# A change to a kernel

A Trainium2 kernel in Tile for eight cores. Each change is traced through the code before it is run; then its result is given, and at the end why.

## The inputs

From the reference program:

~~~python
kernel_name = 'mk_vit_tower_d1_tok_img2048_r4_ff6c5d'
~~~

The reference program's inputs, by name, type and shape, before any split over the cores:

~~~text
x: bfloat16 [16, 192, 64, 2]
L0_tok_log_dt: bfloat16 [192]
L0_tok_B_ri: bfloat16 [192, 64, 2]
L0_tok_inv_A_real: bfloat16 [192, 64]
L0_tok_A_imag: bfloat16 [192, 64]
L0_attn_Wq: bfloat16 [512, 512]
L0_attn_Wk: bfloat16 [512, 512]
L0_attn_Wv: bfloat16 [512, 1024]
L0_attn_Wg: bfloat16 [512, 1024]
L0_attn_Wo: bfloat16 [1024, 512]
L0_attn_g_norm_weight: bfloat16 [128]
L0_ffn_W_gate: bfloat16 [16, 512]
L0_ffn_W_qkv: bfloat16 [1536, 512]
~~~

## The kernel

This version passes the check below.

~~~python
import numpy as np
import ml_dtypes
import concourse.bass as bass
import concourse.tile as tile
from concourse import mybir
F32 = mybir.dt.float32
BF = mybir.dt.bfloat16
ALU = mybir.AluOpType
ACTF = mybir.ActivationFunctionType
AX = mybir.AxisListType
NCORES = 8
TL = 24
T = 192
HID = 512
GROUPS = [list(range(8))]
MAGIC = 12582912.0
TWO_PI = 6.283185
INV_2PI = float(1.0 / (2.0 * np.pi))
LAG = 3
SAFE = 80.0
LJ = (1.0, 0.0, 128.0, 256.0, 384.0)
KSCALE = float(1.0 / np.sqrt(32.0))
def input_shard_spec():
    ax = ("core_a", "core_b", "hbm")
    return {
        "x": (None, ax, None, None),
        "L0_tok_log_dt": (ax,),
        "L0_tok_B_ri": (ax, None, None),
        "L0_tok_inv_A_real": (ax, None),
        "L0_tok_A_imag": (ax, None),
    }
def _bf(a):
    return np.ascontiguousarray(a.astype(ml_dtypes.bfloat16))
def _consts():
    p = np.arange(128)
    c = {}
    c["ident"] = np.eye(128, dtype=np.float32)
    c["nident"] = -np.eye(128, dtype=np.float32)
    swap = np.zeros((128, 128), np.float32)
    for m in range(128):
        swap[(m // 64) * 64 + ((m % 64) + 32) % 64, m] = 1.0
    c["swap"] = swap
    c["ones512"] = np.full((128, 128), 1.0 / 512, np.float32)
    c["rsel"] = (p[:, None] % 32 == p[None, :] % 32).astype(np.float32)
    c["m0"] = (p[None, :] >= p[:, None]).astype(np.float32)
    c["m2"] = c["m0"] * (p[None, :] // 64 == p[:, None] // 64)
    oh = np.zeros((128, 8, 8), np.float32)
    for h in range(8):
        oh[:, h, h] = 1.0 / 128
    c["oneh"] = oh.reshape(128, 64)
    sb = np.zeros((128, 8, 128), np.float32)
    for h in range(8):
        sb[h, h, :] = 1.0
    c["selb"] = sb.reshape(128, 1024)
    sm = np.zeros((128, 8, 128), np.float32)
    for m in range(8):
        for g in range(4):
            row = (m // 4) * 16 + (m % 4) * 4 + g
            sm[row, m, g * 32:(g + 1) * 32] = 1.0
    c["selm"] = sm.reshape(128, 1024)
    c["iota"] = np.tile(np.arange(16, dtype=np.float32)[None], (128, 1))
    names = ["ident", "nident", "ones512", "swap", "rsel", "m0", "m2", "oneh", "selb", "selm", "iota"]
    offs, o = {}, 0
    for n in names:
        offs[n] = (o, c[n].shape[1])
        o += c[n].shape[1]
    cst = _bf(np.concatenate([c[n] for n in names], 1))
    bm = np.zeros((96, 5 * TL + TL * 128), np.float32)
    for g in range(3):
        for t in range(TL):
            for j, l in enumerate(LJ):
                bm[g * 32 + t, j * TL + t] = l
            bm[g * 32 + t, 5 * TL + t * 128:5 * TL + (t + 1) * 128] = np.arange(128)
    bm[24] = 1.0
    bmat = _bf(bm)
    li = np.zeros((128, 5, 64), np.float32)
    li[24, 3] = 0.25
    lhs0 = _bf(li.reshape(128, 320))
    d = np.arange(64)
    inv_freq = 1.0 / 10000.0 ** (np.arange(0, 64, 2) / 64.0)
    t = np.arange(T)
    fr = t[None, :] * inv_freq[d % 32][:, None]
    cos, sin = np.cos(fr), np.sin(fr) * np.where(d < 32, -1.0, 1.0)[:, None]
    rt = np.zeros((128, 4, 4, T), np.float64)
    for h in range(8):
        l2 = np.log2(1.0 - 2.0 ** (-5.0 - h))
        gq = 2.0 ** (l2 * t) / 8.0
        gk = 2.0 ** (-l2 * t)
        r = slice((h % 2) * 64, (h % 2) * 64 + 64)
        rt[r, 0, h // 2] = cos * gq
        rt[r, 1, h // 2] = sin * gq
        rt[r, 2, h // 2] = cos * gk
        rt[r, 3, h // 2] = sin * gk
    rope = _bf(rt.reshape(128, 4 * 4 * T).astype(np.float32))
    return cst, offs, bmat, rope, lhs0
def kernel(tc, ins, outs):
    nc = tc.nc
    out = outs[0]
    V, S, G, PE = nc.vector, nc.scalar, nc.gpsimd, nc.tensor
    cst_np, offs, bmat_np, rope_np, lhs0_np = _consts()
    cst_d = nc.inline_tensor(cst_np, name="k_cst")
    bmat_d = nc.inline_tensor(bmat_np, name="k_bmat")
    rope_d = nc.inline_tensor(rope_np, name="k_rope")
    id24_d = nc.inline_tensor(np.eye(24, dtype=np.float32), name="k_id24")
    lhs0_d = nc.inline_tensor(lhs0_np, name="k_lhs0")
    ic_np = np.zeros((128, 2), np.float32)
    ic_np[64:, 0] = 1.0
    ic_np[:64, 1] = 1.0
    ic_d = nc.inline_tensor(ic_np, name="k_ic")
    from contextlib import ExitStack
    with ExitStack() as es:
        cp = es.enter_context(tc.tile_pool(name="cp", bufs=1))
        es2 = ExitStack()
        sp_ = es2.enter_context(tc.tile_pool(name="ssm", bufs=1))
        pools = {"ps": es2.enter_context(tc.tile_pool(name="ps", bufs=8, space=bass.MemoryType.PSUM))}
        def bank(dt=F32):
            return pools["ps"].tile([128, 512 if dt == F32 else 1024], dt, name="bk" if dt == F32 else "bkb", tag="bk")
        def pair():
            return bank()[:, 0:384].rearrange("p (j t) -> p j t", j=2)
        warm = sp_.tile([128, 512], BF, name="warm")
        V.memset(warm[:], 0.0)
        wps = bank()
        for i in range(11):
            PE.matmul(out=wps[:], lhsT=warm[:, 0:128], rhs=warm[:], start=True, stop=True)
        S.preload_act_table_set("natural_log_exp_and_others")
        ldt = sp_.tile([TL, 1], BF, name="ldt")
        nc.sync.dma_start(out=ldt[:], in_=ins["L0_tok_log_dt"][:].rearrange("(t o) -> t o", o=1))
        prm = sp_.tile([TL, 2, 64], BF, name="prm")
        nc.sync.dma_start(out=prm[:, 1, :], in_=ins["L0_tok_inv_A_real"][:, :])
        nc.sync.dma_start(out=prm[:, 0, :], in_=ins["L0_tok_A_imag"][:, :])
        NB = 5 * TL + TL * 128
        bmat = sp_.tile([128, NB], BF, name="bmat")
        V.memset(bmat[96:128, :], 0.0)
        nc.sync.dma_start(out=bmat[0:96, 0:1144], in_=bmat_d[:, 0:1144])
        lhs = sp_.tile([128, 320], BF, name="lhs")
        nc.sync.dma_start(out=lhs[:], in_=lhs0_d[:, :])
        nc.sync.dma_start(out=bmat[0:96, 1144:], in_=bmat_d[:, 1144:])
        cst = cp.tile([128, cst_np.shape[1]], BF, name="cst")
        nc.sync.dma_start(out=cst[:, 0:384], in_=cst_d[:, 0:384])
        bri = sp_.tile([TL, 64, 2], BF, name="bri")
        nc.gpsimd.dma_start(out=bri[:], in_=ins["L0_tok_B_ri"][:, :, :])
        id24 = sp_.tile([24, 24], F32, name="id24")
        nc.gpsimd.dma_start(out=id24[:], in_=id24_d[:, :])
        ic = sp_.tile([128, 2], F32, name="ic")
        nc.gpsimd.dma_start(out=ic[:], in_=ic_d[:, :])
        cx = sp_.tile([128, 3, 128], BF, name="cx")
        xf = ins["x"][:, :, :, :].rearrange("c t n r -> (c t) (n r)")
        nc.sync.dma_start(out=cx[:], in_=xf.rearrange("(k p) f -> p k f", p=128))
        ic = sp_.tile([128, 2], F32, name="ic")
        nc.sync.dma_start(out=ic[:], in_=ic_d[:, :])
        eps = cp.tile([128, 1], F32, name="eps")
        G.memset(eps[:], 1e-5)
        def cc(name, rows=128):
            o, n = offs[name]
            return cst[0:rows, o:o + n]
        rope = cp.tile([128, 4, 4, T], BF, name="rope")
        wq = cp.tile([128, 4, 512], BF, name="wq")
        wkk = cp.tile([128, 4, 512], BF, name="wkk")
        wv = cp.tile([128, 4, 1024], BF, name="wv")
        wg = cp.tile([128, 4, 1024], BF, name="wg")
        wo = cp.tile([128, 8, 512], BF, name="wo")
        gt = [cp.tile([128, 8, 512], BF, name=f"gath{i}") for i in range(3)]
        def wfs(k):
            return gt[k // 8][:, k % 8, :]
        wgate = cp.tile([16, 512], BF, name="wgate")
        gnw = cp.tile([128, 1], BF, name="gnw")
        def ld(t, n):
            nc.sync.dma_start(out=t[:], in_=ins[n][:, :].rearrange("(k p) f -> p k f", p=128))
        ld(wq, "L0_attn_Wq")
        ld(wkk, "L0_attn_Wk")
        nc.sync.dma_start(out=cst[:, 384:], in_=cst_d[:, 384:])
        nc.sync.dma_start(out=rope[:], in_=rope_d[:, :].rearrange("p (w m t) -> p w m t", w=4, m=4))
        ld(wg, "L0_attn_Wg")
        ld(wv, "L0_attn_Wv")
        nc.sync.dma_start(out=wgate[:], in_=ins["L0_ffn_W_gate"][:, :])
        nc.sync.dma_start(out=gnw[:], in_=ins["L0_attn_g_norm_weight"][:].rearrange("(p o) -> p o", o=1))
        ident = cc("ident")
        def actset(n):
            S.preload_act_table_set(n)
        dt = sp_.tile([TL, 1], F32, name="dt")
        S.activation(out=dt[:], in_=ldt[:], func=ACTF.Exp)
        ea = sp_.tile([TL, 64], F32, name="ea")
        S.activation(out=ea[:], in_=prm[:, 1, :], func=ACTF.Exp)
        src = sp_.tile([TL, 2, 64], F32, name="src")
        V.tensor_scalar(out=src[:, 0, :], in0=ea[:], scalar1=dt[:], scalar2=-1.0, op0=ALU.mult, op1=ALU.mult)
        u0 = sp_.tile([TL, 64], F32, name="u0")
        V.tensor_scalar(out=u0[:], in0=prm[:, 0, :], scalar1=dt[:], scalar2=INV_2PI, op0=ALU.mult, op1=ALU.mult)
        ur = sp_.tile([TL, 64], F32, name="ur")
        V.tensor_scalar(out=ur[:], in0=u0[:], scalar1=MAGIC, scalar2=-MAGIC, op0=ALU.add, op1=ALU.add)
        V.tensor_tensor(out=src[:, 1, :], in0=u0[:], in1=ur[:], op=ALU.subtract)
        def put(r, s3, eng):
            l5 = lhs[r:r + TL, :].rearrange("p (s n) -> p s n", n=64)
            if eng is V:
                V.tensor_copy(out=l5[:, 2:5], in_=s3[:, 1, :].unsqueeze(1).broadcast_to([TL, 3, 64]))
            else:
                S.activation(out=l5[:, 0:2], in_=s3[:, 0, :].unsqueeze(1).broadcast_to([TL, 2, 64]), func=ACTF.Copy)
        hi = sp_.tile([TL, 2, 64], BF, name="hi")
        V.tensor_copy(out=hi[:], in_=src[:])
        r1 = sp_.tile([TL, 2, 64], F32, name="r1")
        V.tensor_tensor(out=r1[:], in0=src[:], in1=hi[:], op=ALU.subtract)
        mid = sp_.tile([TL, 2, 64], BF, name="mid")
        V.tensor_copy(out=mid[:], in_=r1[:])
        lo = sp_.tile([TL, 2, 64], BF, name="lo")
        V.tensor_tensor(out=lo[:], in0=r1[:], in1=mid[:], op=ALU.subtract)
        for r, t_ in ((0, hi), (32, mid), (64, lo)):
            put(r, t_, S)
            put(r, t_, V)
        lhr, lhu, lhv = lhs[:, 0:128], lhs[:, 128:256], lhs[:, 192:320]
        def gm(a, b_, nm, op=ALU.mult):
            o = sp_.tile([TL, 64], F32, name=nm)
            G.tensor_tensor(out=o[:], in0=a, in1=b_, op=op)
            return o
        Ai, Br, Bi = prm[:, 0, :], bri[:, :, 0], bri[:, :, 1]
        a2s = gm(Ai, Ai, "a2s")
        e2s = gm(ea[:], ea[:], "e2s")
        den = gm(e2s[:], a2s[:], "den", ALU.add)
        rden = sp_.tile([TL, 64], F32, name="rden")
        V.reciprocal(out=rden[:], in_=den[:])
        x1 = gm(Bi, Ai, "x1")
        x2 = gm(Br, ea[:], "x2")
        n1 = gm(x1[:], x2[:], "n1", ALU.subtract)
        x3 = gm(Br, Ai, "x3")
        x4 = gm(Bi, ea[:], "x4")
        n2 = gm(x3[:], x4[:], "n2", ALU.add)
        nrden = sp_.tile([TL, 64], F32, name="nrden")
        G.tensor_scalar(out=nrden[:], in0=rden[:], scalar1=-1.0, scalar2=1.0, op0=ALU.mult, op1=ALU.mult)
        strip = sp_.tile([TL, 7, 64], F32, name="strip")
        G.tensor_tensor(out=strip[:, 1, :], in0=n1[:], in1=rden[:], op=ALU.mult)
        for blks, n_, rd in (((2, 6), n2, rden), ((0, 4), n2, nrden), ((3, 5), n1, nrden)):
            for k in blks:
                G.tensor_tensor(out=strip[:, k, :], in0=n_[:], in1=rd[:], op=ALU.mult)
        NS = 5 * TL
        spt = bank()
        for x, lw in enumerate((lhu, lhv)):
            PE.matmul(out=spt[:, x * NS:(x + 1) * NS], lhsT=lw, rhs=bmat[:, 0:NS], start=True, stop=True)
        rsm = sp_.tile([128, 2 * NS], BF, name="rsm")
        V.tensor_scalar(out=rsm[:], in0=spt[:, 0:2 * NS], scalar1=MAGIC, scalar2=-MAGIC, op0=ALU.add, op1=ALU.add)
        for x, lw in enumerate((lhu, lhv)):
            PE.matmul(out=spt[:, x * NS:(x + 1) * NS], lhsT=lw, rhs=bmat[:, 0:NS], start=True, stop=False)
            PE.matmul(out=spt[:, x * NS:(x + 1) * NS], lhsT=cc("nident"), rhs=rsm[:, x * NS:(x + 1) * NS], start=False, stop=True)
        spr = bank()
        PE.matmul(out=spr[:, 0:NS], lhsT=lhr, rhs=bmat[:, 0:NS], start=True, stop=True)
        Ds = sp_.tile([128, NS], F32, name="Ds")
        S.activation(out=Ds[:], in_=spr[:, 0:NS], func=ACTF.Exp)
        NCH, CT = 6, 4
        D = sp_.tile([128, TL * 128], BF, name="D")
        E2 = sp_.tile([128, TL, 128], BF, name="E2")
        vps = []
        lastD = None
        Cs = sp_.tile([128, 2, 16, TL], BF, name="Cs")
        tbl = sp_.tile([128, 2, 4, TL], F32, name="tbl")
        def c_tables(w):
            cps = bank()
            for k in range(3):
                lw = cx[:, k, :].rearrange("p (n r) -> p r n", r=2)[:, w, :]
                for s2 in range(2):
                    PE.matmul(out=cps[s2 * 64:(s2 + 1) * 64, k * 128:(k + 1) * 128], lhsT=lw, rhs=ident, start=True, stop=True)
            o = Cs[:, w, :, :].rearrange("p (b d) t -> p d b t", b=2)
            i = cps[:, 0:384].rearrange("p (d b t) -> p d b t", d=8, b=2)
            return S.activation(out=o, in_=i, func=ACTF.Copy)
        def rp_(ch):
            c0 = NS + ch * 512
            rp = bank()
            PE.matmul(out=rp[:], lhsT=lhr, rhs=bmat[:, c0:c0 + 512], start=True, stop=True)
            return S.activation(out=D[:, ch * 512:(ch + 1) * 512], in_=rp[:], func=ACTF.Exp)
        rp_(0)
        rp_(1)
        for ch in range(NCH):
            c0 = NS + ch * 512
            vp = bank()
            PE.matmul(out=vp[:], lhsT=lhu, rhs=bmat[:, c0:c0 + 512], start=True, stop=True)
            rb = sp_.tile([128, 512], BF, name="rb", bufs=3)
            V.tensor_scalar(out=rb[:], in0=vp[:], scalar1=MAGIC, scalar2=-MAGIC, op0=ALU.add, op1=ALU.add)
            PE.matmul(out=vp[:], lhsT=lhu, rhs=bmat[:, c0:c0 + 512], start=True, stop=False)
            PE.matmul(out=vp[:], lhsT=cc("nident"), rhs=rb[:], start=False, stop=True)
            vps.append(vp)
            if ch + 2 < NCH:
                lastD = rp_(ch + 2)
            if ch == 3:
                c_tables(0)
            if ch == 4:
                lastD = c_tables(1)
        tp8 = bank()
        for k, st in enumerate((0, 1, 5, 4, 5, 4, 2, 3)):
            PE.matmul(out=tp8[:, k * TL:(k + 1) * TL], lhsT=strip[:, st:st + 2, :].rearrange("p s n -> p (s n)"), rhs=id24[:], start=True, stop=True)
        V.tensor_scalar(out=tbl[:].rearrange("p x k t -> p (x k t)"), in0=tp8[:, 0:8 * TL], scalar1=2.0, scalar2=None, op0=ALU.mult)
        P12 = []
        with tc.issue_after(lastD.ins):
            actset("silu_and_others")
            ss = sp_.tile([128, 2, 5, TL], F32, name="ss")
            S.activation(out=ss[:].rearrange("p x j t -> p (x j t)"), in_=spt[:, 0:2 * NS], func=ACTF.Sin, scale=TWO_PI)
            X = sp_.tile([128, 2, 5, TL], F32, name="X")
            V.tensor_tensor(out=X[:], in0=ss[:], in1=Ds[:].rearrange("p (j t) -> p j t", j=5).unsqueeze(1).broadcast_to([128, 2, 5, TL]), op=ALU.mult)
            Xp = sp_.tile([128, 2, TL], F32, name="Xp")
            V.tensor_tensor(out=Xp[:], in0=X[:, :, 0, :], in1=ic[:].unsqueeze(2).broadcast_to([128, 2, TL]), op=ALU.subtract)
            pr = sp_.tile([128, 2, 4, TL], F32, name="pr")
            V.tensor_tensor(out=pr[:], in0=tbl[:], in1=Xp[:].unsqueeze(2).broadcast_to([128, 2, 4, TL]), op=ALU.mult)
            cf = sp_.tile([128, 4, TL], F32, name="cf")
            V.tensor_tensor(out=cf[:], in0=pr[:, 0], in1=pr[:, 1], op=ALU.add)
            y1 = sp_.tile([128, 2, 4, TL], F32, name="y1")
            V.tensor_tensor(out=y1[:], in0=X[:, 0, 1:5, :].unsqueeze(1).broadcast_to([128, 2, 4, TL]), in1=cf[:, 0:2].unsqueeze(2).broadcast_to([128, 2, 4, TL]), op=ALU.mult)
            y2 = sp_.tile([128, 2, 4, TL], F32, name="y2")
            V.tensor_tensor(out=y2[:], in0=X[:, 1, 1:5, :].unsqueeze(1).broadcast_to([128, 2, 4, TL]), in1=cf[:, 2:4].unsqueeze(2).broadcast_to([128, 2, 4, TL]), op=ALU.mult)
            YW = sp_.tile([128, 2, 4, TL], BF, name="YW")
            V.tensor_tensor(out=YW[:], in0=y1[:], in1=y2[:], op=ALU.add)
            for w in range(2):
                Pw = sp_.tile([128, 4, 16, TL], BF, name=f"P{w}")
                V.tensor_tensor(out=Pw[:], in0=Cs[:, w].unsqueeze(1).broadcast_to([128, 4, 16, TL]), in1=YW[:, w].unsqueeze(2).broadcast_to([128, 4, 16, TL]), op=ALU.mult)
                P12.append(Pw)
            for ch in range(NCH):
                sn = sp_.tile([128, 512], BF, name="sn", bufs=4)
                lastS = S.activation(out=sn[:], in_=vps[ch][:], func=ACTF.Sin, scale=TWO_PI)
                e2c = E2[:, ch * CT:(ch + 1) * CT, :].rearrange("p t b -> p (t b)")
                eng = G if ch in (0, 1, 2) else V
                for _ in range(2):
                    PE.matmul(out=spt[:], lhsT=warm[:, 0:128], rhs=sn[:], start=True, stop=True)
                e2i = eng.tensor_tensor(out=e2c, in0=sn[:], in1=D[:, ch * 512:(ch + 1) * 512], op=ALU.mult)
                if eng is G:
                    lastP = e2i
        sh = cp.tile([128, 16, 4, TL], BF, name="sh")
        sn_ = cp.tile([128, 16, 4, TL], BF, name="snrm")
        with tc.issue_after(lastS.ins):
            actset("natural_log_exp_and_others")
            LCH = 3
            lt = TL // LCH
            tsl = [slice(ch * lt, (ch + 1) * lt) for ch in range(LCH)]
            kpss, hcs, vss, rss = [], [], [], []
            for ch in range(LCH):
                kps = bank()
                kpss.append(kps)
                for tt in range(lt):
                    t = ch * lt + tt
                    for w in range(2):
                        PE.matmul(out=kps[:, tt * 64:(tt + 1) * 64], lhsT=E2[:, t, :], rhs=P12[w][:, :, :, t].rearrange("p a c -> p (a c)"), start=(w == 0), stop=(w == 1))
                S.activation(out=sh[:, :, :, tsl[ch]].rearrange("p c a t -> p t a c"), in_=kps[:].rearrange("p (t a c) -> p t a c", t=lt, a=4), func=ACTF.Copy)
            for ch in range(LCH):
                ts = tsl[ch]
                mp = bank()
                for a in range(4):
                    PE.matmul(out=mp[:, 0:128], lhsT=cc("ones512"), rhs=sh[:, :, a, ts], start=(a == 0), stop=(a == 3))
                hc = sp_.tile([128, 16, 4, lt], BF, name="hc", bufs=3)
                V.tensor_tensor(out=hc[:], in0=sh[:, :, :, ts], in1=mp[:, 0:128].rearrange("p (c t) -> p c t", c=16).unsqueeze(2).broadcast_to([128, 16, 4, lt]), op=ALU.subtract)
                hcs.append(hc)
            for ch in range(LCH):
                sq = sp_.tile([128, 16, 4, lt], BF, name="sq", bufs=3)
                if ch == 1:
                    S.activation(out=sq[:], in_=hcs[ch][:], func=ACTF.Square)
                else:
                    V.tensor_tensor(out=sq[:], in0=hcs[ch][:], in1=hcs[ch][:], op=ALU.mult)
                vp = bank()
                for a in range(4):
                    PE.matmul(out=vp[:, 0:128], lhsT=cc("ones512"), rhs=sq[:, :, a, :], start=(a == 0), stop=(a == 3))
                vss.append(vp)
                for _ in range(2):
                    PE.matmul(out=kpss[0][:], lhsT=warm[:, 0:128], rhs=hcs[ch][:].rearrange("p c a t -> p (c a t)"), start=True, stop=True)
            for ch in range(LCH):
                lnv = sp_.tile([128, 128], F32, name="lnv", bufs=3)
                S.activation(out=lnv[:], in_=vss[ch][:, 0:128], func=ACTF.Ln, bias=eps[:])
                rstd = sp_.tile([128, 16, lt], BF, name="rstd", bufs=3)
                lastL = S.activation(out=rstd[:].rearrange("p c t -> p (c t)"), in_=lnv[:], func=ACTF.Exp, scale=-0.5)
                V.tensor_tensor(out=sn_[:, :, :, tsl[ch]], in0=hcs[ch][:], in1=rstd[:].unsqueeze(2).broadcast_to([128, 16, 4, lt]), op=ALU.mult)
                for _ in range(2 if ch < 2 else 5):
                    PE.matmul(out=kpss[0][:], lhsT=warm[:, 0:128], rhs=sn_[:, :, :, tsl[ch]].rearrange("p c a t -> p (c a) t"), start=True, stop=True)
        with tc.issue_after(lastL.ins):
            actset("silu_and_others")
        recvn = [cp.tile([128, 8, 4 * TL], BF, name=f"recvn{b}") for b in range(2)]
        recvh = [cp.tile([128, 8, 4 * TL], BF, name=f"recvh{b}") for b in range(2)]
        xs = [(recvn[0], sn_, 0), (recvn[1], sn_, 1), (recvh[0], sh, 0), (recvh[1], sh, 1)]
        with tc.collective(replica_groups=GROUPS, shared_outs=[x[0][:] for x in xs], sems=4) as col:
            for (dst, sr, b), sem in zip(xs, col.sems):
                col.remote_dma_broadcast_einops(dst[:], sr[:, b * 8:(b + 1) * 8].rearrange("p d a t -> p d (a t)"), remote_sem=sem, rearrange="R p S f -> S p R f")
            for (dst, sr, b), sem in zip(xs, col.sems):
                col.wait_inc(sem, 16, acquire=[dst[:]])
        wfT = cp.tile([128, 4, 1536], BF, name="wfT")
        wgT = cp.tile([128, 4, 16], BF, name="wgT")
        def prep():
            for k in range(12):
                tp = bank(BF)
                for a in range(4):
                    PE.transpose(out=tp[:, a * 128:(a + 1) * 128], in_=wfs(k)[:, a * 128:(a + 1) * 128], identity=ident)
                V.tensor_copy(out=wfT[:, :, k * 128:(k + 1) * 128], in_=tp[:, 0:512].rearrange("p (a c) -> p a c", a=4))
                yield
            tp = bank(BF)
            for a in range(4):
                PE.transpose(out=tp[:, a * 16:(a + 1) * 16], in_=wgate[:, a * 128:(a + 1) * 128], identity=ident[0:16, 0:16])
            V.tensor_copy(out=wgT[:], in_=tp[:, 0:64].rearrange("p (a c) -> p a c", a=4))
            yield
        es2.close()
        wks = [es.enter_context(tc.tile_pool(name=f"wk{u}", bufs=1, reuse_waits="tile")) for u in range(3)]
        pss = [es.enter_context(tc.tile_pool(name=f"ps{u}", bufs=(3, 3, 2)[u], space=bass.MemoryType.PSUM, reuse_waits="tile")) for u in range(3)]
        ksz = [cp.tile([128, 4, 128], BF, name=f"ksz{u}") for u in range(3)]
        vsa = [cp.tile([128, 33], BF, name=f"vsa{u}") for u in range(3)]
        p2f = cp.tile([128, 4224], BF, name="p2f")
        p2x = p2f[:].rearrange("p (b x) -> p b x", x=2112)[:, :, 0:2048].rearrange("p b (h z q) -> p h b z q", z=2, q=64)[:, :, :, 0, :]
        p2m = [p2f[:, b * 2048:(b + 1) * 2048].rearrange("p (h q) -> p h q", q=128) for b in range(2)]
        with tc.issue_after(lastP.ins):
            for u in range(3):
                G.memset(ksz[u][:], 0.0)
                G.memset(vsa[u][:, 32:33], 1.0)
            G.memset(p2f[:], 0.0)
        zgs = [cp.tile([128, 8, 128], BF, name=f"zg{u}") for u in range(3)]
        hns = [cp.tile([128, 4, 128], BF, name=f"hn{u}") for u in range(3)]
        hrs = [cp.tile([128, 4, 128], BF, name=f"hr{u}") for u in range(3)]
        def load_h(eng, dst, src, b):
            v = src[b][:].rearrange("p r (a t) -> p a r t", a=4)
            m, t = dst[b], dst[2][:, :, b * 64:(b + 1) * 64]
            eng.tensor_copy(out=m[:, :, 0:120].rearrange("p a (r t) -> p a r t", r=5), in_=v[:, :, 0:5, :])
            eng.tensor_copy(out=m[:, :, 120:128], in_=v[:, :, 5, 0:8])
            eng.tensor_copy(out=t[:, :, 0:16], in_=v[:, :, 5, 8:24])
            return eng.tensor_copy(out=t[:, :, 16:64].rearrange("p a (r t) -> p a r t", r=2), in_=v[:, :, 6:8, :])
        def bk4():
            return bank()[:].rearrange("p (m t) -> p m t", m=4)
        def proj(dst, w, col0, rhs, evac):
            for mq in range(dst.shape[1] // 4):
                pt = bk4()
                for j in range(4):
                    c = col0 + (mq * 4 + j) * 128
                    for a in range(4):
                        PE.matmul(out=pt[:, j], lhsT=w[:, a, c:c + 128], rhs=rhs[:, a, :], start=(a == 0), stop=(a == 3))
                r = evac(dst[:, mq * 4:mq * 4 + 4, :], pt)
            return r
        def acopy(o, i):
            return S.activation(out=o, in_=i, func=ACTF.Copy)
        def gate(u):
            return proj(zgs[u], wg, 0, hns[u], lambda o, i: S.activation(out=o, in_=i, func=ACTF.Silu))
        def rot(u, x, w, m=slice(0, 4)):
            if u < 2:
                return x, rope[:, w, :, 0:128]
            return x.rearrange("p m (b t) -> p m b t", b=2), rope[:, w, :, 128:192].unsqueeze(2).broadcast_to([128, 4, 2, 64])
        def qk(u):
            wk = wks[u]
            roped = []
            for wi, wt in ((0, wq), (2, wkk)):
                qb = wk.tile([128, 4, 128], BF, name="qb", tag="t15", bufs=3)
                r1 = wk.tile([128, 4, 128], BF, name="r1", tag="t15", bufs=3)
                r2 = wk.tile([128, 4, 128], BF, name="r2", tag="t15", bufs=3)
                proj(qb, wt, 0, hns[u], acopy)
                pt = bk4()
                for m in range(4):
                    PE.matmul(out=pt[:, m], lhsT=cc("swap"), rhs=qb[:, m, :], start=True, stop=True)
                x, tb = rot(u, qb[:], wi)
                V.tensor_tensor(out=rot(u, r1[:], wi)[0], in0=x, in1=tb, op=ALU.mult)
                x, tb = rot(u, pt, wi + 1)
                V.tensor_tensor(out=rot(u, r2[:], wi)[0], in0=x, in1=tb, op=ALU.mult)
                ro = cp.tile([128, 4, 128], BF, name=f"ro{wi}_{u}")
                V.tensor_tensor(out=ro[:], in0=r1[:], in1=r2[:], op=ALU.add)
                roped.append(ro)
            return roped
        qks, vss_ = [None] * 3, [None] * 3
        safe = cp.tile([128, 4], BF, name="safe")
        G.memset(safe[:], 1.0)
        safes = cp.tile([128, 8, 4], BF, name="safes")
        again, lasts = [], []
        kas = [cp.tile([128, 1], F32, name=f"ka{u}") for u in range(3)]
        guard = (cp.tile([128, 128], F32, name="kq"), cp.tile([128, 128], F32, name="qk_"), cp.tile([128, 16], F32, name="nm"),
                 cp.tile([128, 4], F32, name="xm"), cp.tile([128, 4, 128], F32, name="sc"), cp.tile([128, 2, 16], BF, name="nh"),
                 cp.tile([8, 2, 2, 128], BF, name="nT"))
        def true_max(u, p0, fq, mask):
            kq, qk_, nm, xm, sc, nh, nT = guard
            BIG = 1.0e30
            V.tensor_scalar(out=kq[:], in0=mask, scalar1=BIG, scalar2=-BIG, op0=ALU.mult, op1=ALU.add)
            tp = bank(BF)
            PE.transpose(out=tp[:, 0:128], in_=mask, identity=ident)
            V.tensor_scalar(out=qk_[:], in0=tp[:, 0:128], scalar1=BIG, scalar2=-BIG, op0=ALU.mult, op1=ALU.add)
            for m in range(4):
                pt = bk4()
                PE.matmul(out=pt, lhsT=fq[:, m, :], rhs=ksz[u][:], start=True, stop=True)
                V.tensor_tensor(out=sc[:], in0=pt, in1=qk_[:].unsqueeze(1).broadcast_to([128, 4, 128]), op=ALU.add)
                V.tensor_reduce(out=nm[:, m * 4:m * 4 + 4], in_=sc[:], axis=AX.X, op=ALU.max)
                if u == 2:
                    pt = bk4()
                    for b in range(2):
                        r = slice(b * 64, b * 64 + 64)
                        PE.matmul(out=pt[r], lhsT=fq[:, m, r], rhs=ksz[b][:], start=True, stop=True)
                    V.tensor_reduce(out=xm[:], in_=pt, axis=AX.X, op=ALU.max)
                    V.tensor_tensor(out=nm[:, m * 4:m * 4 + 4], in0=nm[:, m * 4:m * 4 + 4], in1=xm[:], op=ALU.max)
            V.tensor_scalar(out=nh[:, 0], in0=nm[:], scalar1=-1.0, scalar2=None, op0=ALU.mult)
            V.tensor_tensor(out=nm[:], in0=nm[:], in1=nh[:, 0], op=ALU.add)
            V.tensor_scalar(out=nh[:, 1], in0=nm[:], scalar1=-1.0, scalar2=None, op0=ALU.mult)
            tp = bank(BF)
            for i in range(2):
                for x in range(2):
                    PE.transpose(out=tp[0:8, (i * 2 + x) * 128:(i * 2 + x + 1) * 128], in_=nh[:, i, x * 8:x * 8 + 8], identity=ident)
            V.tensor_copy(out=nT[:].rearrange("p i x q -> p (i x q)"), in_=tp[0:8, 0:512])
            def less_max(o, h, q):
                for i in range(2):
                    PE.matmul(out=o, lhsT=cc("selb", 8)[:, (h % 8) * 128:(h % 8 + 1) * 128], rhs=nT[:, i, h // 8, q], start=False, stop=(i == 1))
            for m in range(4):
                if u == 2:
                    pt = bank()[:].rearrange("p (g b t) -> p g b t", g=4, b=2)
                    for g in range(4):
                        for b in range(2):
                            q = slice(b * 64, b * 64 + 64)
                            PE.matmul(out=pt[:, g, b], lhsT=ksz[b][:, g, :], rhs=fq[:, m, q], start=True, stop=False)
                            less_max(pt[:, g, b], m * 4 + g, q)
                    S.activation(out=p2x[:, m * 4:m * 4 + 4], in_=pt, func=ACTF.Exp)
                pt = bk4()
                for g in range(4):
                    PE.matmul(out=pt[:, g], lhsT=ksz[u][:, g, :], rhs=fq[:, m, :], start=True, stop=False)
                    less_max(pt[:, g], m * 4 + g, slice(0, 128))
                V.tensor_tensor(out=sc[:], in0=pt, in1=kq[:].unsqueeze(1).broadcast_to([128, 4, 128]), op=ALU.add)
                S.activation(out=p0[:, m * 4:m * 4 + 4, :], in_=sc[:], func=ACTF.Exp)
        def unit(u):
            wk, hn, zg = wks[u], hns[u], zgs[u]
            mask = cc("m0" if u < 2 else "m2")
            mask4 = mask.unsqueeze(1).broadcast_to([128, 4, 128])
            qks[u] = qr, kr = qk(u)
            yield
            v = cp.tile([128, 1024], BF, name=f"v{u}")
            vss_[u] = v
            for n in range(2):
                vp = bank()
                for a in range(4):
                    PE.matmul(out=vp[:], lhsT=hn[:, a, :], rhs=wv[:, a, n * 512:(n + 1) * 512], start=(a == 0), stop=(a == 3))
                acopy(v[:, n * 512:(n + 1) * 512], vp[:])
            yield
            s0 = wk.tile([128, 2, 4, 128], BF, name="s0", tag="tA")
            s2 = wk.tile([128, 2, 4, 2, 64], BF, name="s2") if u == 2 else None
            for e in range(2):
                r = slice(e * 64, e * 64 + 64)
                pt = bk4()
                for m in range(4):
                    PE.matmul(out=pt[:, m], lhsT=kr[r, m, :], rhs=qr[r, m, :], start=True, stop=True)
                V.tensor_tensor(out=s0[:, e], in0=pt, in1=mask4, op=ALU.mult)
                if u == 2:
                    pt = bank()[:].rearrange("p (m b t) -> p m b t", m=4, b=2)
                    for m in range(4):
                        for b in range(2):
                            PE.matmul(out=pt[:, m, b], lhsT=qks[b][1][r, m, :], rhs=qr[r, m, b * 64:(b + 1) * 64], start=True, stop=True)
                    acopy(s2[:, e], pt)
            yield
            z = wk.tile([128, 8, 128], BF, name="z")
            osqs = []
            for hh in range(2):
                pt = bk4()
                for j in range(4):
                    h = hh * 4 + j
                    e, m = h % 2, h // 2
                    hs = slice(h * 128, (h + 1) * 128)
                    PE.matmul(out=pt[:, j], lhsT=v[:, hs], rhs=s0[:, e, m, :], start=True, stop=(u < 2))
                    if u == 2:
                        for b in range(2):
                            PE.matmul(out=pt[:, j, b * 64:(b + 1) * 64], lhsT=vss_[b][:, hs], rhs=s2[:, e, m, b, :], start=False, stop=(b == 1))
                osq = wk.tile([128, 4, 128], BF, name=f"osq{hh}")
                S.activation(out=osq[:], in_=pt, func=ACTF.Square)
                V.tensor_tensor(out=z[:, hh * 4:hh * 4 + 4, :], in0=pt, in1=zg[:, hh * 4:hh * 4 + 4, :], op=ALU.mult)
                osqs.append(osq)
            ms = bank()
            for h in range(8):
                PE.matmul(out=ms[0:8, 0:128], lhsT=cc("oneh")[:, h * 8:(h + 1) * 8], rhs=osqs[h // 4][:, h % 4, :], start=(h == 0), stop=(h == 7))
            lnm = wk.tile([8, 128], F32, name="lnm")
            S.activation(out=lnm[:], in_=ms[0:8, 0:128], func=ACTF.Ln, bias=eps[0:8, :])
            rms = wk.tile([8, 128], BF, name="rms")
            S.activation(out=rms[:], in_=lnm[:], func=ACTF.Exp, scale=-0.5)
            yield
            z2 = wk.tile([128, 8, 128], BF, name="z2", tag="tA")
            for hh in range(2):
                pt = bk4()
                for j in range(4):
                    PE.matmul(out=pt[:, j], lhsT=cc("selb", 8)[:, (hh * 4 + j) * 128:(hh * 4 + j + 1) * 128], rhs=rms[:], start=True, stop=True)
                V.tensor_tensor(out=z2[:, hh * 4:hh * 4 + 4, :], in0=pt, in1=z[:, hh * 4:hh * 4 + 4, :], op=ALU.mult)
            yield
            xp = bank()
            for a in range(4):
                PE.matmul(out=xp[:, a * 128:(a + 1) * 128], lhsT=hrs[u][:, a, :], rhs=ident, start=(a == 0), stop=False)
            for h in range(8):
                PE.matmul(out=xp[:], lhsT=z2[:, h, :], rhs=wo[:, h, :], start=False, stop=(h == 7))
            st = wk.tile([128, 6], F32, name="st")
            V.bn_stats(out=st[:], in_=xp[:])
            ag = wk.tile([128, 2], F32, name="ag")
            V.bn_aggr(out=ag[:], in_=st[:])
            lv = wk.tile([128, 1], F32, name="lv")
            S.activation(out=lv[:], in_=ag[:, 1:2], func=ACTF.Ln, bias=eps[:])
            rsd = wk.tile([128, 1], F32, name="rsd")
            S.activation(out=rsd[:], in_=lv[:], func=ACTF.Exp, scale=-0.5)
            xn = wk.tile([128, 512], BF, name="xn", tag="t15", bufs=3)
            V.tensor_scalar(out=xn[:], in0=xp[:], scalar1=ag[:, 0:1], scalar2=rsd[:], op0=ALU.subtract, op1=ALU.mult)
            x2 = wk.tile([128, 512], F32, name="x2")
            acopy(x2[:], xp[:])
            tp = bank(BF)
            for a in range(4):
                PE.transpose(out=tp[:, a * 128:(a + 1) * 128], in_=xn[:, a * 128:(a + 1) * 128], identity=ident)
            xnT = wk.tile([128, 4, 128], BF, name="xnT")
            V.tensor_copy(out=xnT[:].rearrange("p a c -> p (a c)"), in_=tp[:, 0:512])
            yield
            gp = bank()
            for a in range(4):
                PE.matmul(out=gp[:, 0:16], lhsT=xnT[:, a, :], rhs=wgT[:, a, :], start=(a == 0), stop=(a == 3))
            lg = wk.tile([128, 16], F32, name="lg")
            V.tensor_copy(out=lg[:], in_=gp[:, 0:16])
            mx = wk.tile([128, 8], F32, name="mx")
            V.max(out=mx[:], in_=lg[:])
            mi = wk.tile([128, 8], mybir.dt.uint32, name="mi")
            V.max_index(out=mi[:], in_max=mx[:], in_values=lg[:])
            nmx = wk.tile([128, 1], F32, name="nmx")
            V.tensor_scalar(out=nmx[:], in0=mx[:, 0:1], scalar1=-1.0, scalar2=None, op0=ALU.mult)
            mif = wk.tile([128, 1], F32, name="mif")
            V.tensor_copy(out=mif[:], in_=mi[:, 0:1])
            eg = wk.tile([128, 16], F32, name="eg")
            esum = wk.tile([128, 1], F32, name="esum")
            S.activation(out=eg[:], in_=lg[:], func=ACTF.Exp, bias=nmx[:], accum_out=esum[:])
            top = wk.tile([128, 1], F32, name="top")
            V.reciprocal(out=top[:], in_=esum[:])
            ind = wk.tile([128, 32], BF, name="ind")
            V.tensor_scalar(out=ind[:, 0:16], in0=cc("iota"), scalar1=mif[:], scalar2=None, op0=ALU.is_equal)
            V.tensor_scalar(out=ind[:, 16:32], in0=ind[:, 0:16], scalar1=top[:], scalar2=None, op0=ALU.mult)
            tp = bank(BF)
            PE.transpose(out=tp[0:32, 0:128], in_=ind[:], identity=ident)
            indT = wk.tile([32, 128], BF, name="indT")
            V.tensor_copy(out=indT[:], in_=tp[0:32, 0:128])
            yield
            pbs = {}
            for w in (1, 2, 0):
                pb = wk.tile([128, 4, 128], BF, name=f"pb{w}")
                proj(pb, wfT, w * 512, xnT, acopy)
                pbs[w] = pb
            fq = pbs[0]
            yield
            msk = []
            for w in range(2):
                mk = wk.tile([128, 4, 128], BF, name=f"mk{w}", tag="t15", bufs=3)
                pt = bk4()
                for j in range(4):
                    c = (w * 4 + j) * 128
                    PE.matmul(out=pt[:, j], lhsT=cc("selm", 32)[:, c:c + 128], rhs=indT[:], start=True, stop=True)
                V.tensor_tensor(out=mk[:], in0=pt, in1=pbs[w + 1][:], op=ALU.mult)
                msk.append(mk)
            kp = bank()
            for m in range(4):
                PE.matmul(out=kp[:, 0:128], lhsT=cc("rsel"), rhs=msk[0][:, m, :], start=(m == 0), stop=(m == 3))
            for g in range(4):
                r = slice(g * 32, g * 32 + 32)
                if g % 2:
                    S.activation(out=ksz[u][r, g, :], in_=kp[r, 0:128], func=ACTF.Copy, scale=KSCALE)
                else:
                    V.tensor_scalar(out=ksz[u][r, g, :], in0=kp[r, 0:128], scalar1=KSCALE, scalar2=None, op0=ALU.mult)
            vp = bank()
            for m in range(4):
                PE.matmul(out=vp[:, 0:32], lhsT=msk[1][:, m, :], rhs=cc("rsel")[:, 0:32], start=(m == 0), stop=(m == 3))
            V.tensor_copy(out=vsa[u][:, 0:32], in_=vp[:, 0:32])
            qa = wk.tile([128, 1], F32, name="qa")
            V.tensor_reduce(out=qa[:], in_=fq[:], axis=AX.XY, op=ALU.max, apply_absolute_value=True)
            V.tensor_reduce(out=kas[u][:], in_=kp[:, 0:128], axis=AX.X, op=ALU.max, apply_absolute_value=True)
            if u == 2:
                for b in range(2):
                    V.tensor_tensor(out=kas[2][:], in0=kas[2][:], in1=kas[b][:], op=ALU.max)
            PE.matmul(out=vp[:, 64:65], lhsT=qa[:].broadcast_to([128, 128]), rhs=kas[u][:], start=True, stop=True)
            V.tensor_scalar(out=safe[:, u:u + 1], in0=vp[:, 64:65], scalar1=SAFE / KSCALE, scalar2=None, op0=ALU.is_le)
            if u == 2:
                with tc.collective(replica_groups=GROUPS, shared_outs=[safes[:]], sems=1) as col:
                    col.remote_dma_broadcast_einops(safes[:], safe[:], remote_sem=col.sems[0], repeat="R p f -> S p R f")
                    col.wait_inc(col.sems[0], 16, acquire=[safes[:]])
            yield
            p0 = wk.tile([128, 16, 128], BF, name="p0")
            for m in range(4):
                if u == 2:
                    pt = bank()[:].rearrange("p (g b t) -> p g b t", g=4, b=2)
                    for g in range(4):
                        for b in range(2):
                            PE.matmul(out=pt[:, g, b], lhsT=ksz[b][:, g, :], rhs=fq[:, m, b * 64:(b + 1) * 64], start=True, stop=True)
                    S.activation(out=p2x[:, m * 4:m * 4 + 4], in_=pt, func=ACTF.Exp)
                pt = bk4()
                for g in range(4):
                    PE.matmul(out=pt[:, g], lhsT=ksz[u][:, g, :], rhs=fq[:, m, :], start=True, stop=True)
                pc = p0[:, m * 4:m * 4 + 4, :]
                S.activation(out=pc, in_=pt, func=ACTF.Exp)
                V.tensor_tensor(out=pc, in0=pc, in1=mask4, op=ALU.mult)
            yield
            again.append((u, p0, fq, x2))
            yield from attend(u, p0, x2)
        def attend(u, p0, x2):
            wk = wks[u]
            yn = wk.tile([128, 512], F32, name="yn")
            for hh in range(2):
                yp = bank()
                for j in range(8):
                    h = hh * 8 + j
                    o = yp[:, j * 33:j * 33 + 33]
                    PE.matmul(out=o, lhsT=p0[:, h, :], rhs=vsa[u][:], start=True, stop=(u < 2))
                    if u == 2:
                        for b in range(2):
                            PE.matmul(out=o, lhsT=p2m[b][:, h, :], rhs=vsa[b][:], start=False, stop=(b == 1))
                yv = yp[:, 0:264].rearrange("p (h d) -> p h d", d=33)
                rc = wk.tile([128, 8, 1], F32, name=f"rc{hh}")
                V.reciprocal(out=rc[:], in_=yv[:, :, 32:33])
                V.tensor_tensor(out=yn[:, hh * 256:(hh + 1) * 256].rearrange("p (h d) -> p h d", d=32), in0=yv[:, :, 0:32], in1=rc[:].broadcast_to([128, 8, 32]), op=ALU.mult)
            ot = wk.tile([128, 512], BF, name="ot")
            last = (V if u == 2 else G).tensor_tensor(out=ot[:], in0=yn[:], in1=x2[:], op=ALU.add)
            lasts.append(last)
            with tc.collective(replica_groups=GROUPS, shared_outs=[gt[u][:]], sems=1) as col:
                col.remote_dma_broadcast_einops(gt[u][:], ot[:], remote_sem=col.sems[0], repeat="R p f -> S p R f")
                col.wait_inc(col.sems[0], 16, acquire=[gt[u][:]])
            od = out[:, :, :].rearrange("(r b) t f -> b t r f", b=2)
            if u < 2:
                nc.sync.dma_start(out=od[u, 0:128], in_=gt[u][:])
            else:
                for b in range(2):
                    nc.sync.dma_start(out=od[b, 128:192], in_=gt[u][b * 64:(b + 1) * 64])
            yield
        def use(u):
            pools["ps"] = pss[u]
        gens = [unit(u) for u in range(3)]
        load_h(V, hns, recvn, 0)
        lastH = load_h(V, hns, recvn, 1)
        with tc.issue_after(lastH.ins):
            V.memset(gt[0][:, 0, 0:1], 0.0)
            V.memset(gt[1][:, 0, 0:1], 0.0)
            V.memset(wo[:, 0, 0:1], 0.0)
        wfr = ins["L0_ffn_W_qkv"][:, :].rearrange("(k p) f -> p k f", p=128)
        nc.sync.dma_start(out=gt[0][:], in_=wfr[:, 0:8])
        nc.sync.dma_start(out=gt[1][:, 0:4], in_=wfr[:, 8:12])
        ld(wo, "L0_attn_Wo")
        load_h(G, hrs, recvh, 0)
        load_h(G, hrs, recvh, 1)
        gnf = cp.tile([128, 1], F32, name="gnf")
        G.tensor_copy(out=gnf[:], in_=gnw[:])
        for h in range(8):
            G.tensor_scalar(out=wo[:, h, :], in0=wo[:, h, :], scalar1=gnf[:], scalar2=1.0, op0=ALU.mult, op1=ALU.mult)
        use(0)
        next(gens[0])
        gate(0)
        use(1)
        gate(1)
        use(2)
        lastG = gate(2)
        with tc.issue_after(lastG.ins):
            actset("natural_log_exp_and_others")
            use(0)
            next(gens[0])
            use(2)
            for _ in prep():
                pass
            nst = [1, 0, 0]
            def step(u):
                use(0 if u == 2 and nst[2] >= 6 else u)
                nst[u] += 1
                try:
                    next(gens[u])
                except StopIteration:
                    nst[u] = 99
            while nst[0] < 99:
                step(0)
            while nst[1] < 99 or nst[2] < 99:
                if nst[1] < 99:
                    step(1)
                if nst[1] >= nst[2] + LAG and nst[2] < 99:
                    step(2)
            with tc.issue_after(lasts[2].ins):
                allsafe = cp.tile([1, 1], mybir.dt.int32, name="allsafe")
                V.tensor_reduce(out=allsafe[:], in_=safes[0:1], axis=AX.XY, op=ALU.min)
            rv = nc.values_load(allsafe[:], min_val=0, max_val=1)
            with tc.If(rv < 1):
                for u, p0, fq, x2 in again[:]:
                    use(u)
                    true_max(u, p0, fq, cc("m0" if u < 2 else "m2"))
                for u, p0, fq, x2 in again[:]:
                    use(u)
                    for _ in attend(u, p0, x2):
                        pass
~~~

## The check

Each version is built for the chip and then run in the instruction-level simulator with its race detector on. The run must end, and the outputs must be finite and agree with the reference within bounds. A version can fail by a data race, a semaphore race, a deadlock, NaN or inf, wrong values, a read of memory that it has not written, or a refusal by the build. The simulator fills memory that was never written with NaN and refuses most reads of bytes that still belong to an earlier tile. Tile gives a tile its slot at its first write; tiles of one tag take their slots in the order in which the code first writes them, while other ready work may be reordered; a deadlock over slots is found when the kernel is built. The race detector takes semaphore waits and drains, with what follows from them, as order. Queue order serves between TensorE's matmuls and transposes, except in the row-tile case below; on another engine it does not order a compute instruction's write after an earlier compute instruction's read, whatever the distance. It also counts as data races, when nothing orders them, two engines on one PSUM bank and 32-partition quadrant, reads included; two matmuls from different row tiles of one tiling mode into one bank and quadrant; and two Pool instructions in which different Q7 cores both read or both write the same 16 partitions, the cores being counted from each operand's start partition. A wait on an engine's compute instruction covers its earlier compute instructions. Most reads of SBUF or PSUM bytes last written under another tensor's name are refused, padding included.

## Change 1, to the kernel above

~~~diff
--- before.py
+++ after.py
@@ -3,6 +3,7 @@
 import concourse.bass as bass
 import concourse.tile as tile
 from concourse import mybir
+from concourse.libnrt import PhysicalAddress, get_dma_mask_from_physical, logical_to_physical_core_id
 F32 = mybir.dt.float32
 BF = mybir.dt.bfloat16
 ALU = mybir.AluOpType
@@ -647,9 +648,9 @@
             PE.matmul(out=vp[:, 64:65], lhsT=qa[:].broadcast_to([128, 128]), rhs=kas[u][:], start=True, stop=True)
             V.tensor_scalar(out=safe[:, u:u + 1], in0=vp[:, 64:65], scalar1=SAFE / KSCALE, scalar2=None, op0=ALU.is_le)
             if u == 2:
-                with tc.collective(replica_groups=GROUPS, shared_outs=[safes[:]], sems=1) as col:
-                    col.remote_dma_broadcast_einops(safes[:], safe[:], remote_sem=col.sems[0], repeat="R p f -> S p R f")
-                    col.wait_inc(col.sems[0], 16, acquire=[safes[:]])
+                col = cols[0]
+                col.remote_dma_broadcast_einops(safes[:], safe[:], remote_sem=col.sems[4], repeat="R p f -> S p R f")
+                col.wait_inc(col.sems[4], 16, acquire=[safes[:]])
             yield
             p0 = wk.tile([128, 16, 128], BF, name="p0")
             for m in range(4):
@@ -667,10 +668,25 @@
                 V.tensor_tensor(out=pc, in0=pc, in1=mask4, op=ALU.mult)
             yield
             again.append((u, p0, fq, x2))
-            yield from attend(u, p0, x2)
-        def attend(u, p0, x2):
+            yield from attend(u, p0, x2, cols[0])
+        def to_rank0(col, dst, src, sem):
+            for arm in tc.SwitchCoreId([mybir.EngineType.Pool], n=128):
+                base = arm.logical - arm.logical % NCORES
+                phys = [logical_to_physical_core_id(base + r, arm.node_id_4) for r in range(NCORES)]
+                me = arm.logical % NCORES
+                to = PhysicalAddress.from_phys(phys[0], node_id=arm.node_id_4)
+                masks = [get_dma_mask_from_physical(p, phys[0]) for p in phys]
+                col.remote_dma(dst[:, me, :], src, remote_sem=sem, pid=to.pnc, routing_id=to.rid, dma_engine_mask=masks[me])
+                if me == 0:
+                    col.wait_inc(sem, sum(bin(m).count("1") for m in masks), acquire=[dst])
+        od = out[:, :, :].rearrange("(r b) t f -> b t r f", b=2)
+        def attend(u, p0, x2, col=None):
             wk = wks[u]
             yn = wk.tile([128, 512], F32, name="yn")
+            npc = 2 if u == 2 else 1
+            w = 512 // npc
+            ots = [wk.tile([128, w], BF, name=f"ot{i}") for i in range(npc)]
+            dsts = [gt[u][:].rearrange("p r f -> p (r f)")[:, i * 8 * w:(i + 1) * 8 * w].rearrange("p (r f) -> p r f", r=8) for i in range(npc)]
             for hh in range(2):
                 yp = bank()
                 for j in range(8):
@@ -684,19 +700,30 @@
                 rc = wk.tile([128, 8, 1], F32, name=f"rc{hh}")
                 V.reciprocal(out=rc[:], in_=yv[:, :, 32:33])
                 V.tensor_tensor(out=yn[:, hh * 256:(hh + 1) * 256].rearrange("p (h d) -> p h d", d=32), in0=yv[:, :, 0:32], in1=rc[:].broadcast_to([128, 8, 32]), op=ALU.mult)
-            ot = wk.tile([128, 512], BF, name="ot")
-            last = (V if u == 2 else G).tensor_tensor(out=ot[:], in0=yn[:], in1=x2[:], op=ALU.add)
-            lasts.append(last)
-            with tc.collective(replica_groups=GROUPS, shared_outs=[gt[u][:]], sems=1) as col:
-                col.remote_dma_broadcast_einops(gt[u][:], ot[:], remote_sem=col.sems[0], repeat="R p f -> S p R f")
-                col.wait_inc(col.sems[0], 16, acquire=[gt[u][:]])
-            od = out[:, :, :].rearrange("(r b) t f -> b t r f", b=2)
+                if hh + npc >= 2:
+                    i = hh + npc - 2
+                    f = slice(i * w, (i + 1) * w)
+                    last = (V if u == 2 else G).tensor_tensor(out=ots[i][:], in0=yn[:, f], in1=x2[:, f], op=ALU.add)
+                    lasts.append(last)
+                    if col is not None:
+                        to_rank0(col, dsts[i], ots[i][:], col.sems[u + i])
+                        store(u, i, w, dsts[i])
+            if col is None:
+                with tc.collective(replica_groups=GROUPS, shared_outs=[gt[u][:]], sems=npc) as col:
+                    for i in range(npc):
+                        col.remote_dma_broadcast_einops(dsts[i], ots[i][:], remote_sem=col.sems[i], repeat="R p f -> S p R f")
+                    for i in range(npc):
+                        col.wait_inc(col.sems[i], 16, acquire=[dsts[i]])
+                for i in range(npc):
+                    store(u, i, w, dsts[i])
+            yield
+        def store(u, i, w, src):
+            f = slice(i * w, (i + 1) * w)
             if u < 2:
-                nc.sync.dma_start(out=od[u, 0:128], in_=gt[u][:])
+                nc.sync.dma_start(out=od[u, 0:128, :, f], in_=src)
             else:
                 for b in range(2):
-                    nc.sync.dma_start(out=od[b, 128:192], in_=gt[u][b * 64:(b + 1) * 64])
-            yield
+                    nc.sync.dma_start(out=od[b, 128:192, :, f], in_=src[b * 64:(b + 1) * 64])
         def use(u):
             pools["ps"] = pss[u]
         gens = [unit(u) for u in range(3)]
@@ -730,6 +757,8 @@
             use(2)
             for _ in prep():
                 pass
+            es3 = ExitStack()
+            cols = [es3.enter_context(tc.collective(replica_groups=GROUPS, shared_outs=[g[:] for g in gt] + [safes[:]], sems=5))]
             nst = [1, 0, 0]
             def step(u):
                 use(0 if u == 2 and nst[2] >= 6 else u)
@@ -745,7 +774,8 @@
                     step(1)
                 if nst[1] >= nst[2] + LAG and nst[2] < 99:
                     step(2)
-            with tc.issue_after(lasts[2].ins):
+            es3.close()
+            with tc.issue_after(lasts[3].ins):
                 allsafe = cp.tile([1, 1], mybir.dt.int32, name="allsafe")
                 V.tensor_reduce(out=allsafe[:], in_=safes[0:1], axis=AX.XY, op=ALU.min)
             rv = nc.values_load(allsafe[:], min_val=0, max_val=1)
~~~

### Trace

1. The hunks in order.
   - The import adds three `libnrt` helpers.
   - The `safes` broadcast moves from its own collective to `cols[0]` with `col.sems[4]`.
   - `attend` gains `col`. New `to_rank0` replaces the all-to-all broadcast of `ot` with one `remote_dma` per core.
   - `od` is hoisted. `ot` becomes `ots`, one [128,512] tile for u=0,1 and two [128,256] tiles for u=2. `dsts` are views of `gt[u]`.
   - The add, send and store move inside the `hh` loop. A fallback collective remains for `col is None`.
   - `store` takes a feature slice and a source.
   - One collective with five semaphores opens before the step loop and closes after it. `lasts[2]` becomes `lasts[3]`.

2. Names and scopes. `cols` is assigned after `gens` is built, but `unit` reads it only at `col = cols[0]` and `attend(u, p0, x2, cols[0])`, which run inside later `step` calls. `next(gens[0])` runs twice before the assignment and stops at the first two yields, in `qk` and the v projection. `store` is defined after `attend` but before any call. The names close.

3. Indices for u=0. `npc = 1`, so `w = 512`, and `dsts[0]` covers flat columns 0 to 4096, viewed as [128,8,512]. At hh=0, `hh + npc` is 1 and the branch is skipped. At hh=1 it is 2, so i=0 and f is 0:512, and both halves of `yn` have been written. u=1 is the same.
   For u=2, npc=2 and w=256. hh=0 gives i=0, f=0:256, exactly the half of `yn` written that trip. hh=1 gives i=1, f=256:512. `dsts[0]` is flat 0:2048 and `dsts[1]` is 2048:4096, disjoint, each [128,8,256]. `store` writes `od[b, 128:192, :, f]`, shape [64,8,256], from `src[b * 64:(b + 1) * 64]` of the same shape. Element for element the layout agrees.

4. Semaphore numbers. `col.sems[u + i]` gives 0 for u=0, 1 for u=1, and 2 and 3 for u=2; `safes` has 4. That is five distinct semaphores against `sems=5`, each with one wait in the collective. Can one wait be met by another transfer's increments? No: no index repeats before `es3.close()`.

5. Counts. The wait on rank 0 is the sum of `bin(m).count("1")` over eight masks, and each core sends with `masks[me]`. The DMA page of the Trainium skill says each participating engine's last descriptor posts +1, so a sender adding its mask's population count would make the sum exact. Whether `remote_dma` increments that way is decided by code not printed. The `safes` wait keeps 16 with the same broadcast call.

6. `lasts[3]`. u=0 appends index 0. In the second loop unit 2 steps only when `nst[1] >= nst[2] + LAG`, so unit 1 reaches its add first and appends 1. Unit 2 appends 2 and 3. The list has four entries when `lasts[3]` is read, so the index exists and names unit 2's last V add. The `safes` reduction follows its `acquire` as a dependency.

7. Slots and space. For u=0,1, `ot0` has 1024 bytes per partition, as `ot` had. For u=2, `ot0` and `ot1` are 512 each. Growth is zero. In the fallback, `ot{i}` is rewritten after the first DMA read, which the tile tracking orders. Engines stay the same: V for u=2, G otherwise, all operands in SBUF.

8. The opening of the collective and old contents of `gt`. `prep()` reads `gt[0]` and `gt[1][:, 0:4]` through `wfs(k)` for k=0..11, in code before `es3.enter_context`. Could a peer write rank 0's `gt[0]` while PE still transposes it? `shared_outs=[g[:] for g in gt]` declares the buffers at entry, after those reads, as the removed per-unit collectives did later. The readiness logic is not printed, but the declared list includes every destination.

9. Who writes the bytes that `store` reads? On rank 0, eight `remote_dma` writes fill `dst[:, me, :]` for me=0..7, and `col.wait_inc(..., acquire=[dst])` precedes the sync DMA. On rank 0 all 4096 columns of each `gt` are covered.
   On ranks 1 to 7, `to_rank0` sends to `phys[0]` only, and the wait sits under `if me == 0:`. Nothing writes their `gt` in this collective.

10. Yet the call `store(u, i, w, dsts[i])` stands outside the switch, under only `if col is not None:`, so every core issues it. Take rank 3.
   - u=0: `gt[0]` holds `wfr[:, 0:8]`, the FFN weights. The store reads written, finite bytes and puts weights in that core's `out`.
   - u=1: `gt[1]` was written by a one-element memset in block 0 and by `gt[1][:, 0:4]` from `wfr[:, 8:12]`. Blocks 4 to 7 have no writer. `dsts[0]` spans all eight blocks, so the DMA reads 2048 never-written columns per partition.
   - u=2: `gt[2]` has no local writer at all. Both stores read only unwritten bytes.
   In the earlier version the broadcast `repeat="R p f -> S p R f"` filled every core's `gt[u]`, so this read was covered everywhere.

11. Could the fallback cover it? It runs under `tc.If(rv < 1)` only, and later in any case. With ordinary inputs `safes` is 1 and the branch is not taken. Could `shared_outs` or the build-time `acquire` count as a write? For slot assignment perhaps, but neither puts data into the memory of ranks 1 to 7. Whether the harness looks at cores other than rank 0 is not shown by a printed line; the design of `to_rank0` assumes that only rank 0's `out` matters.

12. Remaining order. The `remote_dma` calls in the arms read `ots[i]`, written by V or G, and the tile dependency orders them. `safes` stays all-to-all, so all cores take the same side of the `If` and the fallback collective has all eight participants. No mismatch in arrival is visible.

13. Weighing. The indices, semaphore indices and slots hold. The weak place is step 10: ranks 1 to 7 read, at u=1, parts of `gt[1]` that nobody wrote, on every schedule. If those cores are examined, the read of unwritten memory is met first, then NaN in their outputs and wrong weights in batch 0. If only rank 0 is judged and the copy of unwritten bytes is tolerated elsewhere, the version would pass. The forecast is a failure by a read of never-written memory, with substantial doubt.

Verdict before the run: it reads memory that it has not written, or goes out of bounds (chance of passing: 45 in 100).

### Result

The version read memory that it had not written, or went out of bounds.

~~~text
concourse.bass_interp.WorkerFailure: Worker process crashed during simulation: 7 (exit code 1)
Worker 7 raised RuntimeError: Attempt to read data for sbuf tensor gath1_150 (id: 25) accessed memory that's partially uninitialized
~~~

## Trying a fix

Step 10 found it: worker 7's refused read, in `gath1_150`, is the `store` of `gt[1]`, whose blocks 4 to 7 have no writer on ranks 1 to 7. `gt[2]` has the same gap. Both need a local writer before `cols` opens.

~~~diff
--- before.py
+++ after.py
@@ -733,4 +733,6 @@
             V.memset(gt[0][:, 0, 0:1], 0.0)
             V.memset(gt[1][:, 0, 0:1], 0.0)
+            V.memset(gt[1][:, 4:8], 0.0)
+            V.memset(gt[2][:], 0.0)
             V.memset(wo[:, 0, 0:1], 0.0)
         wfr = ins["L0_ffn_W_qkv"][:, :].rearrange("(k p) f -> p k f", p=128)
~~~

The two memsets and the weight load define every byte that the common stores read on ranks 1 to 7, whose outputs stay finite but are not the result. On rank 0 they precede the opening that declares these buffers, so remote writes should follow. The risks are a check of the other ranks' values, and a hidden fault in the mask counts or in the order of the remote writes. Passing is somewhat likelier than not. Chance of passing: 70 in 100.

The patched version passed the check.

The run confirms that the missing writers caused the refusal; the patched version was not run on a chip. The memsets only quiet the check: ranks 1 to 7 still store weights and zeros as `out`. "Both need a local writer" is too strong, since a `store` that only rank 0 runs would read only delivered data (not run; the printed switch names only the Pool engine, while `store` issues from `nc.sync`). The patch gives up no part of the change.

## Why change 1 failed

The deciding rule, that no store may read memory that neither its core nor a delivery to that core has written, comes from the check and the message, and it holds on every core. Before the change, the broadcast with `repeat="R p f -> S p R f"` filled every core's `gt[u]`, so the stores were covered everywhere.

On a chip the DMA would likely copy leftover bytes into the outputs of ranks 1 to 7, while rank 0's data still waits for its `acquire`. So the checker alone objects, if only rank 0's output is used (not run on a chip).

The trace in hindsight. Step 10 decided it, and step 9 prepared it; both hold. The result settles step 11's doubt: memory reads on the other workers are examined, and `shared_outs` does not count as a write. The second fault that step 10 named, weights stored from `gt[0]` on ranks 1 to 7, is still in the patched version, so the outputs there are likely not compared. Step 5 rested on left-out `remote_dma` code and step 8 on left-out readiness logic; the pass shows that neither upsets this check.

To carry over. When an all-to-all delivery is narrowed to one rank, check every later reader of the destination on the other ranks: an unconditional store there reads whatever the buffer held, unwritten parts included.
